# A change to a kernel

A Trainium2 kernel in Tile for eight cores. Each change is traced through the code before it is run; then its result is given, and at the end why.

## The inputs

From the reference program:

~~~python
kernel_name = 'mk_conv_attn_hybrid_d2_conv_nchw768_r4_b6fe8a'
~~~

The reference program's inputs, by name, type and shape, before any split over the cores:

~~~text
x: bfloat16 [4, 192, 16, 16]
L0_conv_w1: bfloat16 [2, 8, 24, 24]
L0_conv_b1: bfloat16 [2, 8, 24]
L0_conv_w2: bfloat16 [2, 8, 24, 24]
L0_conv_b2: bfloat16 [2, 8, 24]
L1_attn_w_qkv: bfloat16 [192, 576]
L1_attn_b_qkv: bfloat16 [576]
L1_attn_w_proj: bfloat16 [192, 192]
L1_attn_b_proj: bfloat16 [192]
L1_ffn_w_gate: bfloat16 [192, 16]
L1_ffn_expert_bias: bfloat16 [16]
L1_ffn_wg: bfloat16 [16, 192, 384]
L1_ffn_wu: bfloat16 [16, 192, 384]
L1_ffn_wd: bfloat16 [16, 384, 192]
L1_ffn_swg: bfloat16 [192, 384]
L1_ffn_swu: bfloat16 [192, 384]
L1_ffn_swd: bfloat16 [384, 192]
~~~

## The kernel

This version passes the check below.

~~~python
import ml_dtypes
import numpy as np
import concourse.bass as bass
from concourse import mybir
F32 = mybir.dt.float32
BF = mybir.dt.bfloat16
FP = mybir.dt.float16
ALU = mybir.AluOpType
ACT = mybir.ActivationFunctionType
AX = mybir.AxisListType
LAM = 0.01
MODES = ((0, 64), (64, 128), (112, 144))
def input_shard_spec():
    return {"x": (("core_a", "core_b"), None, None, None)}
def _dft():
    j = np.arange(16)
    mh, mw = np.repeat(j, 16), np.tile(j, 16)
    kh, kw = np.repeat(j, 9), np.tile(np.arange(9), 16)
    ph = 2 * np.pi * ((np.outer(kh, mh) + np.outer(kw, mw)) % 16) / 16
    wt = np.where((kw == 0) | (kw == 8), 1.0, 2.0)[:, None]
    fr, fi = np.cos(ph) / 16, -np.sin(ph) / 16
    gr, gi = wt * np.cos(ph) / 16, -wt * np.sin(ph) / 16
    ft = np.concatenate([fr, fi], 0).T.reshape(128, 2, 288)
    g = np.stack([gr, gi], 0).reshape(2, 144, 64, 4).transpose(0, 1, 3, 2)
    gt = np.zeros((128, 3, 4, 64))
    for k, (m0, m1) in enumerate(MODES):
        n = m1 - m0
        for r in range(2):
            gt[r * n : r * n + n, k] = g[r, m0:m1]
            if k == 2:
                gt[r * n : r * n + MODES[1][1] - m0, k] = 0.0
    return ft.reshape(128, 576).astype(np.float16), gt.reshape(128, 768).astype(np.float16)
def _consts():
    c = np.zeros((128, 340), np.float32)
    c[:, 0:128] = np.eye(128)
    for b in range(4):
        c[24 * b : 24 * b + 24, 128 + 24 * b : 152 + 24 * b] = 1.0
    c[:, 224:320] = -c[:, 128:224]
    c[:, 320:336] = np.arange(16)
    c[:, 336:340] = np.repeat(np.eye(4), 32, axis=0)
    return c.astype(ml_dtypes.bfloat16)
SEL = 1024
def _dispatch_consts():
    return (np.triu(np.ones((128, 128)), 1) - SEL * np.eye(128)).astype(np.float16)
SEGS = (
    (0, 0, 0, 0, 128, 0),
    (1, 2, 3, 64, 192, 0),
    (0, 1, 1, 64, 192, 0),
    (1, 1, 2, 0, 128, 0),
    (1, 0, 0, 128, 192, 0),
    (1, 0, 1, 0, 64, 64),
    (0, 2, 2, 128, 192, 0),
    (0, 2, 3, 0, 64, 64),
)
def kernel(tc, ins, outs):
    nc = tc.nc
    PE, V, A, G, S = nc.tensor, nc.vector, nc.scalar, nc.gpsimd, nc.sync
    ET = mybir.EngineType
    out = outs[0]
    ft_np, g_np = _dft()
    ft_d = nc.inline_tensor(ft_np, name="ft_const")
    g_d = nc.inline_tensor(g_np, name="g_const")
    c_d = nc.inline_tensor(_consts(), name="b_const")
    e_d = nc.inline_tensor(_dispatch_consts(), name="d_const")
    with tc.sbuf_pool(name="main", bufs=1) as sb, tc.sbuf_pool(name="wk", bufs=2) as wk, tc.psum_pool(name="ps", bufs=6) as ps, tc.psum_pool(name="pf", bufs=1) as pf:
        def bank(shape, dt, name):
            return ps.tile(shape, dt, name=name, tag="bank")
        bankA = pf.tile([128, 512], F32, name="bankA")
        bankB = pf.tile([128, 512], F32, name="bankB")
        xr = sb.tile([128, 2, 192], BF, name="xr")
        ft = sb.tile([128, 2, 288], FP, name="ft")
        cst = sb.tile([128, 340], BF, name="cst")
        w1p = sb.tile([96, 4, 24], BF, name="w1p")
        w2p = sb.tile([96, 4, 24], BF, name="w2p")
        w1bd = sb.tile([97, 3, 2, 96], BF, name="w1bd")
        w2bd = sb.tile([97, 3, 2, 96], BF, name="w2bd")
        gc = sb.tile([128, 3, 4, 64], FP, name="gc")
        wqkv = sb.tile([97, 2, 576], BF, name="wqkv")
        wpA = sb.tile([128, 192], BF, name="wpA")
        wpB = sb.tile([65, 192], BF, name="wpB")
        wgt = sb.tile([64, 3, 16], BF, name="wgt")
        ebr = sb.tile([128, 16], BF, name="ebr")
        row = lambda ap: ap.rearrange("(u f) -> u f", u=1)
        S.dma_start(out=ft[:], in_=ft_d[:, :].rearrange("p (q k) -> p q k", q=2))
        A.dma_start(out=xr[:], in_=ins["x"].rearrange("b c h w -> (b c h w)").rearrange("(p q c) -> p q c", p=128, q=2))
        with nc.allow_non_contiguous_dma("small"):
            S.dma_start(out=w1p[:], in_=ins["L0_conv_w1"].rearrange("r (h n) i o -> (n i) (r h) o", h=2))
            S.dma_start(out=cst[:], in_=c_d[:, :])
            S.dma_start(out=w2p[:], in_=ins["L0_conv_w2"].rearrange("r (h n) i o -> (n i) (r h) o", h=2))
        S.dma_start(out=w1bd[96:97, 1:3, :, :].rearrange("u r h p -> u (r h p)"), in_=row(ins["L0_conv_b1"].rearrange("r n o -> (r n o)")))
        S.dma_start(out=w2bd[96:97, 1:3, :, :].rearrange("u r h p -> u (r h p)"), in_=row(ins["L0_conv_b2"].rearrange("r n o -> (r n o)")))
        cum = sb.tile([128, 128], FP, name="cum")
        wsgu = sb.tile([128, 1152], BF, name="wsgu")
        wsd = sb.tile([128, 3, 192], BF, name="wsd")
        wgu = sb.tile([128, 16, 3, 384], BF, name="wgu")
        wda = sb.tile([128, 16, 576], BF, name="wda")
        ogu = sb.tile([128, 8, 3, 384], BF, name="ogu")
        oda = sb.tile([128, 8, 576], BF, name="oda")
        def load_gu(k, u):
            src = ins["L1_ffn_" + ("wg", "wu")[u]][4 * k : 4 * k + 4]
            S.dma_start(out=wgu[64 * u : 64 * u + 64, 4 * k : 4 * k + 4].rearrange("p e q f -> p e (q f)"), in_=src.rearrange("e (p q) f -> p e (q f)", q=3))
        def load_d(k):
            S.dma_start(out=wda[:, 4 * k : 4 * k + 4, :], in_=ins["L1_ffn_wd"][4 * k : 4 * k + 4].rearrange("e (p q) f -> p e (q f)", p=128))
        load_gu(0, 0)
        S.dma_start(out=gc[:], in_=g_d[:, :].rearrange("p (k i g) -> p k i g", k=3, i=4))
        S.dma_start(out=wqkv[0:96], in_=ins["L1_attn_w_qkv"].rearrange("(p q) f -> p q f", q=2))
        S.dma_start(out=wqkv[96:97, 0, :], in_=row(ins["L1_attn_b_qkv"]))
        load_gu(0, 1)
        S.dma_start(out=wpA[:], in_=ins["L1_attn_w_proj"][0:128, :])
        S.dma_start(out=wpB[0:64], in_=ins["L1_attn_w_proj"][128:192, :])
        S.dma_start(out=wpB[64:65, :], in_=row(ins["L1_attn_b_proj"]))
        load_d(0)
        S.dma_start(out=wgt[:], in_=ins["L1_ffn_w_gate"].rearrange("(p q) f -> p q f", q=3))
        S.dma_start(out=ebr[:], in_=row(ins["L1_ffn_expert_bias"]).to_broadcast([128, 16]))
        load_gu(1, 0)
        S.dma_start(out=cum[:], in_=e_d[:, :])
        S.dma_start(out=wsgu[0:64], in_=ins["L1_ffn_swg"].rearrange("(p q) f -> p (q f)", p=64))
        S.dma_start(out=wsgu[64:128], in_=ins["L1_ffn_swu"].rearrange("(p q) f -> p (q f)", p=64))
        S.dma_start(out=wsd[:], in_=ins["L1_ffn_swd"].rearrange("(p q) f -> p q f", p=128))
        load_gu(1, 1)
        for k in (2, 3):
            load_gu(k, 0)
            load_gu(k, 1)
        for k in (1, 2, 3):
            load_d(k)
        ident, iota = cst[:, 0:128], cst[:, 320:336]
        mine = [sb.tile([96, 128], BF, name=f"mine{q}") for q in range(2)]
        with tc.manual_schedule(engines={ET.PE, ET.Activation, ET.DVE, ET.Pool}):
            wz = sb.tile([128, 256], FP, name="wz")
            V.memset(wz[:], 0.0)
            scratch = [bankB]
            def spin(cols):
                while cols > 0:
                    n = min(256, cols)
                    PE.matmul(scratch[0][:, 0:n], wz[:, 0:128], wz[:, 0:n], start=True, stop=True)
                    cols -= n
            nlam = sb.tile([128, 1], F32, name="nlam")
            eps5 = sb.tile([128, 1], F32, name="eps5")
            dmy = sb.tile([1, 8], F32, name="dmy")
            V.memset(eps5[:], 1e-5)
            V.memset(nlam[:], -LAM)
            A.activation(dmy[0:1, 0:1], eps5[0:1, :], ACT.Sqrt)
            vhalf = V.snap(V.partition_id() % 2)
            xs = [sb.tile([97, 288], FP, name=f"xs{h}") for h in range(2)]
            o1s = [sb.tile([97, 288], FP, name=f"o1s{h}") for h in range(2)]
            for h in range(2):
                G.memset(xs[h][96:97, :], 1.0)
            for h in range(2):
                G.memset(o1s[h][96:97, 0:144], 1.0)
            o2s = [sb.tile([128, 192], FP, name=f"o2s{k}") for k in range(3)]
            hT = sb.tile([97, 2, 256], FP, name="hT")
            oTA = sb.tile([128, 128], FP, name="oTA")
            oTB = sb.tile([65, 128], FP, name="oTB")
            G.memset(hT[96:97, 0, :], 1.0)
            G.memset(oTB[64:65, :], 1.0)
            vs = sb.tile([128, 2, 12, 17], FP, name="vs")
            G.memset(vs[:, :, :, 16:17], 1.0)
            identh = sb.tile([128, 128], FP, name="identh")
            blk = lambda ap: ap.rearrange("p (b o) -> p b o", b=4)
            msk, nmsk = blk(cst[0:96, 128:224]), blk(cst[0:96, 224:320])
            bcw = lambda w, r, h: w[:, 2 * r + h, :].unsqueeze(1).to_broadcast([96, 4, 24])
            for h in range(2):
                for r in range(2):
                    V.tensor_tensor(out=blk(w1bd[0:96, 2 * r, h, :]), in0=bcw(w1p, r, h), in1=msk, op=ALU.mult)
                G.tensor_tensor(out=blk(w1bd[0:96, 1, h, :]), in0=bcw(w1p, 1, h), in1=nmsk, op=ALU.mult)
            for h in range(2):
                for r in range(2):
                    G.tensor_tensor(out=blk(w2bd[0:96, 1 + r, h, :]), in0=bcw(w2p, r, h), in1=msk, op=ALU.mult)
                G.tensor_tensor(out=blk(w2bd[0:96, 0, h, :]), in0=bcw(w2p, 1, h), in1=nmsk, op=ALU.mult)
            nidt = sb.tile([128, 128], BF, name="nidt")
            nident = nidt[:, :]
            wqk = sb.tile([97, 2, 832], BF, name="wqk")
            for q in range(2):
                kk = 97 - q
                G.memset(wqk[0:kk, q, :], 0.0)
                G.tensor_copy(wqk[0:kk, q, 0:768].rearrange("p (h d) -> p h d", d=32)[:, :, 0:16], wqkv[0:kk, q, 0:384].rearrange("p (h d) -> p h d", d=16))
            G.tensor_scalar_mul(nident, ident, -1.0)
            qk = sb.tile([128, 4, 384], FP, name="qk")
            spin(3072)
            xps = [bank([96, 288], F32, f"xps{h}") for h in range(2)]
            for h in range(2):
                for q in range(2):
                    PE.matmul(xps[h][:], xr[:, q, 96 * h : 96 * h + 96], ft[:, q, :], start=(q == 0), stop=(q == 1))
            A.copy(xs[0][0:96, :], xps[0][:])
            V.tensor_copy(xs[1][0:96, :], xps[1][:])
            V.tensor_copy(identh[:], ident)
            o1ps = [bank([96, 288], F32, f"o1ps{h}") for h in range(2)]
            for h in range(2):
                PE.matmul(o1ps[h][:, 0:144], w1bd[0:97, 1, h, :], xs[h][0:97, 144:288], start=True, stop=False, skip_group_check=True)
                PE.matmul(o1ps[h][:, 144:288], w1bd[0:97, 2, h, :], xs[h][0:97, 0:144], start=False, stop=False, skip_group_check=True)
                PE.matmul(o1ps[h][:], w1bd[0:96, 0, h, :], xs[h][0:96, :], start=False, stop=True, skip_group_check=True)
            A.activation(o1s[0][0:96, :], o1ps[0][:], ACT.Relu)
            V.tensor_scalar_max(o1s[1][0:96, :], o1ps[1][:], 0.0)
            tps = bankA[:, 0:384].rearrange("p (s c) -> p s c", s=2)
            tdst = lambda s: tps[s[5] : s[5] + s[4] - s[3], s[0], :].rearrange("p (g j) -> p j g", j=3)[:, s[1], :]
            for n, sg in enumerate(SEGS):
                PE.matmul(tdst(sg), xr[:, sg[2] % 2, sg[3] : sg[4]], ident.rearrange("p (g a) -> p a g", a=2)[:, sg[2] // 2, :], start=(n == 0), stop=False, skip_group_check=True)
            o2ps = [bank([2 * (m1 - m0), 192], F32, f"o2ps{k}") for k, (m0, m1) in enumerate(MODES)]
            for k, (m0, m1) in enumerate(MODES):
                n = m1 - m0
                for h in range(2):
                    for c in range(2):
                        for r in range(2):
                            kk = 97 - c
                            PE.matmul(
                                o2ps[k][n * r : n * r + n, 96 * h : 96 * h + 96], o1s[h][0:kk, 144 * c + m0 : 144 * c + m1], w2bd[0:kk, 1 + r - c, h, :],
                                start=(h == 0 and c == 0), stop=(h == 1 and c == 1), skip_group_check=True, tile_position=(0, n * r),
                            )
            tb = wk.tile([128, 192], FP, name="ssb")
            tcc = wk.tile([128, 192], FP, name="ssc")
            ta = [wk.tile([128, 192], F32, name=f"ssa{k}") for k in range(2)]
            V.tensor_scalar_min(ta[0][:], o2ps[0][:], -LAM)
            V.scalar_tensor_tensor(out=o2s[0][:], in0=o2ps[0][:], scalar=LAM, in1=ta[0][:], op0=ALU.max, op1=ALU.add)
            A.activation(tb[:], o2ps[1][:], ACT.Relu, bias=nlam[:])
            A.activation(tcc[:], o2ps[1][:], ACT.Relu, bias=nlam[:], scale=-1.0)
            V.tensor_scalar_min(ta[1][0:64, :], o2ps[2][:], -LAM)
            V.tensor_sub(o2s[1][:], tb[:], tcc[:])
            V.scalar_tensor_tensor(out=o2s[2][0:64, :], in0=o2ps[2][:], scalar=LAM, in1=ta[1][0:64, :], op0=ALU.max, op1=ALU.add)
            spin(768)
            for k, (m0, m1) in enumerate(MODES):
                for n, sg in enumerate(SEGS):
                    kk = 2 * (m1 - m0)
                    PE.matmul(tdst(sg), o2s[k][0:kk, sg[3] : sg[4]], gc[0:kk, k, sg[2], :], start=False, stop=(k == 2 and n == 7), skip_group_check=True)
            st = wk.tile([128, 2, 6], F32, name="st")
            mv = wk.tile([128, 2, 2], F32, name="mv")
            hn = sb.tile([128, 2, 192], FP, name="hn")
            src = [tps[:, bass.ds(vhalf, 1), :], tps[:, bass.ds(1 - vhalf, 1), :]]
            for s in range(2):
                V.bn_stats(out=st[:, s, :], in_=src[s].rearrange("p a c -> p (a c)"))
            rs = wk.tile([128, 2, 1], F32, name="rs1")
            for s in range(2):
                V.bn_aggr(out=mv[:, s, :], in_=st[:, s, :])
                A.activation(rs[:, s, :], mv[:, s, 1:2], ACT.Sqrt, bias=eps5[:])
            A.activation(dmy[0:1, 1:2], eps5[0:1, :], ACT.Exp)
            for i in range(2):
                V.reciprocal(rs[:, i, :], rs[:, i, :])
            for i in range(2):
                V.tensor_scalar(out=hn[:, i : i + 1, :], in0=src[i], scalar1=mv[:, i, 0:1], scalar2=rs[:, i, 0:1], op0=ALU.subtract, op1=ALU.mult)
            thi = sb.tile([128, 192], FP, name="thi")
            tlo = sb.tile([128, 192], FP, name="tlo")
            spin(3072)
            hTp = [bank([96, 256], FP, f"hTp{q}") for q in range(2)]
            for i in range(2):
                for q in range(2):
                    PE.transpose(hTp[q][:, 128 * i : 128 * i + 128], hn[:, i, :].rearrange("p (c q) -> p q c", q=2)[:, q, :], identh[:])
            V.tensor_copy(hT[0:96, 0, :], hTp[0][:])
            A.copy(hT[0:96, 1, :], hTp[1][:])
            V.tensor_copy(thi[:].unsqueeze(1), src[0])
            V.tensor_sub(tlo[:].unsqueeze(1), src[0], thi[:].unsqueeze(1))
            spin(512)
            scratch[0] = bankB[:, 256:512]
            h0 = (0, 4, 8, 10)
            win = lambda chunk, kk, col: wqk[0:kk, chunk, 2 * col : 2 * col + 128]
            def project(t, parts):
                for c0, c1, engine in parts:
                    xp = bank([128, c1 - c0], F32, f"qk{t}{c0}")
                    for d0, d1, col in ((0, 128, 0), (128, 384, 192)):
                        if d0 >= c0 and d1 <= c1:
                            dst = xp[:, d0 - c0 : d1 - c0]
                            PE.matmul(dst, win(0, 97, col + 16 * h0[t]), hT[0:97, 0, 0 : d1 - d0], start=(d0 == c0), stop=False, skip_group_check=True)
                            PE.matmul(dst, win(1, 96, col + 16 * h0[t]), hT[0:96, 1, 0 : d1 - d0], start=False, stop=(d1 == c1), skip_group_check=True)
                    (A.copy if engine is A else V.tensor_copy)(qk[:, t, c0:c1], xp[:])
            for t in range(2):
                project(t, ((128, 384, A), (0, 128, V)))
            project(2, ((0, 384, V),))
            qs, ks = qk[:, :, 0:128], qk[:, :, 128:384]
            units = [(i, 0, 1, i, 4 + i) for i in range(4)] + [(i, 2, 3, 8 + i, 10 + i) for i in range(2)]
            mx = sb.tile([128, 12], BF, name="mx")
            stp, pt = {}, {}
            def score_t(us):
                for u in us:
                    stp[u] = bank([128, 2, 2, 128], F32, f"stp{u}")
                    pt[u] = wk.tile([128, 2, 2, 128], BF, name="pt", bufs=6)
                for a in range(2):
                    for kc in range(2):
                        for u in us:
                            score_block(stp[u][:], u, a, kc, start=(a == 0 and kc == 0))
                for u in us:
                    A.activation(pt[u][:], stp[u][:], ACT.Exp, scale=0.25)
            def score_block(dst, u, a, kc, start):
                t, p0 = units[u][1 + a], 32 * units[u][0]
                PE.matmul(
                    dst[:, a, kc, :], ks[p0 : p0 + 16, t, 128 * kc : 128 * kc + 128], qs[p0 : p0 + 16, t, :],
                    start=start, stop=(a == 1 and kc == 1), skip_group_check=True, tile_position=(p0, 0),
                )
            def shifted(u):
                rows, cols = bankA[:, :].rearrange("p (a k) -> p a k", a=2), bankA[:, :].rearrange("p (a k t) -> p a k t", a=2, k=2)
                for a in range(2):
                    i, t, p0 = units[u][0], units[u][1 + a], 32 * units[u][0]
                    PE.matmul(rows[:, a, :], qs[p0 : p0 + 16, t, :], ks[p0 : p0 + 16, t, :], start=True, stop=True, tile_position=(p0, 0))
                V.tensor_reduce(out=mx[:, 2 * u : 2 * u + 2], in_=rows, axis=AX.X, op=ALU.max)
                for a in range(2):
                    PE.matmul(
                        cols[:, a, :, :], mx[:, 2 * u + a : 2 * u + a + 1].to_broadcast([128, 128]), nident.unsqueeze(1).to_broadcast([128, 2, 128]),
                        start=(a == 0), stop=False, skip_group_check=True,
                    )
                for a in range(2):
                    for kc in range(2):
                        score_block(cols, u, a, kc, start=False)
                A.activation(pt[u][:], cols, ACT.Exp, scale=0.25)
            def weighted(us):
                for u in us:
                    for a in range(2):
                        h = units[u][3 + a]
                        for kc in range(2):
                            PE.matmul(ops[h // 8][:, h % 8, :], pt[u][:, a, kc, :], vs[:, kc, h, :], start=(kc == 0), stop=(kc == 1))
            sq = sb.tile([128, 4, 384], BF, name="sq")
            nm = wk.tile([128, 1], BF, name="nm")
            nmx = wk.tile([1, 1], F32, name="nmx")
            safe = wk.tile([1, 1], mybir.dt.int32, name="safe")
            score_t((0, 1, 2, 3))
            for t in range(2):
                G.tensor_tensor(out=sq[:, t, :], in0=qk[:, t, :], in1=qk[:, t, :], op=ALU.mult)
            V.tensor_tensor(out=sq[:, 2, :], in0=qk[:, 2, :], in1=qk[:, 2, :], op=ALU.mult)
            project(3, ((0, 384, V),))
            V.tensor_tensor(out=sq[:, 3, :], in0=qk[:, 3, :], in1=qk[:, 3, :], op=ALU.mult)
            iom, ioo = sb.tile([128, 32], FP, name="iom"), sb.tile([128, 256], FP, name="ioo")
            jobs, ones = sb.tile([128, 8, 16], FP, name="jobs"), sb.tile([128, 16], FP, name="ones")
            G.iota(iom[:], [[1, 32]], base=-SEL, channel_multiplier=0, allow_small_or_imprecise_dtypes=True)
            G.iota(ioo[:], [[1, 256]], base=32 - SEL, channel_multiplier=0, allow_small_or_imprecise_dtypes=True)
            G.iota(jobs[:], [[1, 8], [0, 16]], base=0, channel_multiplier=0, allow_small_or_imprecise_dtypes=True)
            G.memset(ones[:], 1.0)
            vps = bank([128, 2, 192], F32, "vps")
            for s in range(2):
                PE.matmul(vps[:, s, :], hT[0:97, 0, 128 * s : 128 * s + 128], wqkv[0:97, 0, 384:576], start=True, stop=False)
                PE.matmul(vps[:, s, :], hT[0:96, 1, 128 * s : 128 * s + 128], wqkv[0:96, 1, 384:576], start=False, stop=True)
            V.tensor_copy(vs[:, :, :, 0:16], vps[:].rearrange("p s (h d) -> p s h d", h=12))
            spin(512)
            score_t((4, 5))
            ops = [bankB[:, 0:136].rearrange("p (h d) -> p h d", h=8), None]
            npb = bank([128, 512], F32, "nps")
            nps = npb[:, 0:48].rearrange("p (n h) -> p n h", n=12)
            for n in range(12):
                PE.matmul(nps[:, n, :], sq[:, n // 3, 128 * (n % 3) : 128 * (n % 3) + 128], cst[:, 336:340], start=(n == 0), stop=(n == 11), skip_group_check=True)
            V.tensor_reduce(out=nm[:], in_=npb[:, 0:48], axis=AX.X, op=ALU.max)
            ops[1] = bank([128, 4, 17], F32, "opsB")
            weighted((0,))
            nmT = bank([1, 128], BF, "nmT")
            PE.transpose(nmT[:], nm[:], ident)
            scratch[0] = npb[:, 256:512]
            weighted((1, 2, 3))
            on = sb.tile([128, 12, 16], FP, name="on")
            onf = on[:].rearrange("p h d -> p (h d)")
            rec = wk.tile([128, 12, 1], F32, name="rec")
            oTp = [bank([128, 128], FP, "oTpA"), bank([64, 128], FP, "oTpB")]
            pps = bank([128, 192], F32, "pps")
            def reciprocals(part):
                V.reciprocal(rec[:, 8 * part : 8 * part + 8 - 4 * part], ops[part][:, :, 16:17])
            def normalize(part):
                h0_, n = 8 * part, 8 - 4 * part
                V.tensor_tensor(out=on[:, h0_ : h0_ + n, :], in0=ops[part][:, :, 0:16], in1=rec[:, h0_ : h0_ + n].to_broadcast([128, n, 16]), op=ALU.mult)
            def residual():
                PE.matmul(pps[:], identh[:], thi[:], start=True, stop=False)
                PE.matmul(pps[:], identh[:], tlo[:], start=False, stop=False)
            V.tensor_reduce(out=nmx[:], in_=nmT[:], axis=AX.X, op=ALU.max)
            reciprocals(0)
            V.tensor_scalar(out=safe[:], in0=nmx[:], scalar1=300.0, scalar2=None, op0=ALU.is_le)
            normalize(0)
            weighted((4,))
            residual()
            spin(256)
            weighted((5,))
            spin(384)
            PE.transpose(oTp[0][:], onf[:, 0:128], identh[:])
            reciprocals(1)
            normalize(1)
            V.tensor_copy(oTA[:], oTp[0][:])
            small = nc.values_load(safe[0:1, 0:1], min_val=0, max_val=1, skip_runtime_bounds_check_because="the result of a comparison")
            spin(192)
            PE.transpose(oTp[1][:], onf[:, 128:192], identh[:])
            V.tensor_copy(oTB[0:64, :], oTp[1][:])
            spin(128)
            PE.matmul(pps[:], oTA[:], wpA[:], start=False, stop=False)
            spin(640)
            PE.matmul(pps[:], oTB[:], wpB[:], start=False, stop=True)
            with tc.If(small < 1, preferred_fallthrough_block=False):
                for u in range(6):
                    shifted(u)
                weighted(range(6))
                for part in range(2):
                    reciprocals(part)
                    normalize(part)
                PE.transpose(oTp[0][:], onf[:, 0:128], identh[:])
                PE.transpose(oTp[1][:], onf[:, 128:192], identh[:])
                V.tensor_copy(oTA[:], oTp[0][:])
                V.tensor_copy(oTB[0:64, :], oTp[1][:])
                residual()
                PE.matmul(pps[:], oTA[:], wpA[:], start=False, stop=False)
                PE.matmul(pps[:], oTB[:], wpB[:], start=False, stop=True)
            scratch[0] = bankA
            A.activation(dmy[0:1, 2:3], eps5[0:1, :], ACT.Sqrt)
            ts = sb.tile([128, 192], FP, name="ts")
            h2 = sb.tile([128, 192], FP, name="h2")
            h2x = sb.tile([128, 3, 2, 64], FP, name="h2x")
            h2c = lambda q: h2x[:, q].rearrange("p d c -> p (d c)")
            st2 = wk.tile([128, 6], F32, name="st2")
            mv2 = wk.tile([128, 1, 2], F32, name="mv2")
            V.bn_stats(out=st2[:], in_=pps[:])
            V.bn_aggr(out=mv2[:, 0, :], in_=st2[:])
            xc = sb.tile([128, 192], FP, name="xc")
            rs2 = wk.tile([128, 1], F32, name="rs2")
            V.tensor_scalar(out=xc[:], in0=pps[:], scalar1=mv2[:, 0, 0:1], scalar2=None, op0=ALU.subtract)
            A.activation(rs2[:], mv2[:, 0, 1:2], ACT.Sqrt, bias=eps5[:])
            A.activation(dmy[0:1, 3:4], eps5[0:1, :], ACT.Silu)
            V.reciprocal(rs2[:], rs2[:])
            thirds = lambda t: t.rearrange("p (c q) -> p q c", q=3)
            V.tensor_scalar(out=h2[:], in0=xc[:], scalar1=rs2[:], scalar2=None, op0=ALU.mult)
            G.tensor_copy(h2x[:], thirds(h2[:]).unsqueeze(2).to_broadcast([128, 3, 2, 64]))
            spin(1664)
            xcT = sb.tile([64, 3, 128], FP, name="xcT")
            xcTp = bank([64, 3, 128], FP, "xcTp")
            for q in range(3):
                PE.transpose(xcTp[:, q, :], thirds(xc[:])[:, q, :], identh[:])
            V.tensor_copy(xcT[:], xcTp[:])
            h2T = sb.tile([128, 3, 128], FP, name="h2T")
            h2Tp = bank([128, 3, 128], FP, "h2Tp")
            for q in range(3):
                for d in range(2):
                    PE.transpose(h2Tp[64 * d : 64 * d + 64, q, :], thirds(h2[:])[:, q, :], identh[:], tile_position=(0, 64 * d))
            A.copy(ts[:], pps[:])
            yT = [bankB[0:96, 0:128], bankA[0:96, 0:128]]
            comb = sb.tile([128, 16], FP, name="comb")
            m8 = wk.tile([128, 8], F32, name="m8")
            i8 = wk.tile([128, 8], mybir.dt.uint32, name="i8")
            dl = wk.tile([128, 1], F32, name="dl")
            th = wk.tile([128, 1], F32, name="th")
            w2 = wk.tile([128, 2], F32, name="w2")
            oh = wk.tile([128, 2, 16], FP, name="oh")
            lpt = bank([128, 512], F32, "lps")
            lps = lpt[:, 0:16]
            V.tensor_copy(h2T[:], h2Tp[:])
            spin(128)
            for q in range(3):
                PE.matmul(lps, xcT[:, q, :], wgt[:, q, :], start=(q == 0), stop=(q == 2), skip_group_check=True)
            lg = wk.tile([128, 16], F32, name="lg")
            V.scalar_tensor_tensor(out=lg[:], in0=lps, scalar=rs2[:], in1=ebr[:], op0=ALU.mult, op1=ALU.add)
            V.max(out=m8[:], in_=lg[:])
            V.max_index(out=i8[:], in_max=m8[:], in_values=lg[:])
            V.tensor_tensor(out=oh[:], in0=iota.unsqueeze(1).to_broadcast([128, 2, 16]), in1=i8[:, 0:2].unsqueeze(2).to_broadcast([128, 2, 16]), op=ALU.is_equal)
            V.tensor_sub(dl[:], m8[:, 0:1], m8[:, 1:2])
            spin(256)
            sg_, pn = bank([128, 3, 128], F32, "gs"), bank([128, 2, 16], F32, "pn")
            hgp = {g: bank([128, 3, 128], F32, f"hgp{g}") for g in range(2)}
            su_ = bank([128, 3, 128], F32, "us")
            for m in range(3):
                for q in range(3):
                    for r, dst in ((0, sg_), (1, su_)):
                        wv = wsgu[:, :].rearrange("p (q c i) -> p q i c", q=3, i=3)
                        PE.matmul(dst[:, m, :], wv[64 * r : 64 * r + 64, q, m, :], h2T[64 * r : 64 * r + 64, q, :], start=(q == 0), stop=(q == 2), tile_position=(64 * r, 0))
            ssg = wk.tile([128, 3, 128], BF, name="ssg")
            sat = wk.tile([128, 3, 128], BF, name="sat")
            A.activation(th[:], dl[:], ACT.Tanh, scale=0.5)
            A.activation(ssg[:], sg_[:], ACT.Silu)
            for j in range(2):
                PE.matmul(pn[:, 0, :], cum[:], oh[:, j, :], start=(j == 0), stop=False, skip_group_check=True)
            for j in range(2):
                PE.matmul(pn[:, 1, :], ones[:, 0:1].to_broadcast([128, 128]), oh[:, j, :], start=False, stop=(j == 1), skip_group_check=True)
            disp = sb.tile([128, 24, 32], FP, name="disp")
            hgs = sb.tile([128, 6, 3, 128], FP, name="hgs")
            dispf = disp[:].rearrange("p e s -> p (e s)")
            def slots(g, pos, n=1):
                V.tensor_tensor(
                    out=disp[:, 4 * g : 4 * g + 4 * n, :], in0=pos[:, 0, 4 * g : 4 * g + 4 * n].unsqueeze(2).to_broadcast([128, 4 * n, 32]),
                    in1=iom[:].unsqueeze(1).to_broadcast([128, 4 * n, 32]), op=ALU.is_equal,
                )
            def copy(engine, dst, src):
                (A.copy if engine is A else V.tensor_copy)(dst, src)
            def gather(g, engine=A):
                if g not in hgp:
                    hgp[g] = bank([128, 3, 128], F32, f"hgp{g}")
                for q in range(3):
                    PE.matmul(hgp[g][:, q, :], h2c(q), dispf[:, 128 * g : 128 * g + 128], start=(q == 0), stop=(q == 2), skip_group_check=True)
                if g == 0:
                    A.copy(hgs[:, 0, 0], hgp[0][:, 0])
                    A.copy(hgs[:, 0, 1:3], hgp[0][:, 1:3])
                else:
                    copy(engine, hgs[:, g], hgp[g][:])
            x1, x2, x3, xb, xd, xo, xt = [wk.tile([128, 16], F32, name=f"x{i}") for i in range(7)]
            pnc = wk.tile([128, 2, 16], F32, name="pnc")
            eb = wk.tile([1, 8, 16], F32, name="eb")
            ef = wk.tile([1, 8], F32, name="ef")
            nb = wk.tile([1, 1], mybir.dt.int32, name="nb")
            ei = wk.tile([1, 8], mybir.dt.int32, name="ei")
            cmb0 = wk.tile([128, 16], F32, name="cmb0")
            xp2 = wk.tile([128, 2, 16], F32, name="xp2")
            os2 = wk.tile([128, 2, 1], F32, name="os2")
            slots(0, pn)
            V.tensor_copy(pnc[:], pn[:])
            V.tensor_scalar(out=x1[:], in0=pn[:, 1, :], scalar1=32.5, scalar2=None, op0=ALU.is_gt)
            slots(1, pnc)
            V.scalar_tensor_tensor(out=x2[:], in0=pnc[:, 1, :], scalar=64.5, in1=x1[:], op0=ALU.is_gt, op1=ALU.add)
            slots(2, pnc, 2)
            V.scalar_tensor_tensor(out=x3[:], in0=pnc[:, 1, :], scalar=96.5, in1=x2[:], op0=ALU.is_gt, op1=ALU.add)
            V.tensor_scalar(out=xt[:], in0=pnc[:, 0, :], scalar1=32.0 - SEL, scalar2=-2048.0, op0=ALU.is_lt, op1=ALU.mult)
            V.tensor_tensor_scan(out=xb[:], data0=ones[:], data1=x3[:], initial=0.0, op0=ALU.mult, op1=ALU.add)
            V.tensor_tensor(out=eb[:], in0=xb[0:1, :].unsqueeze(1).to_broadcast([1, 8, 16]), in1=jobs[0:1], op=ALU.is_le)
            V.tensor_sub(xd[:], xb[:], x3[:])
            V.tensor_copy(nb[:], xb[0:1, 15:16])
            V.tensor_reduce(out=ef[:], in_=eb[:], axis=AX.X, op=ALU.add)
            V.scalar_tensor_tensor(out=xo[:], in0=xd[:], scalar=32.0, in1=pnc[:, 0, :], op0=ALU.mult, op1=ALU.add)
            V.tensor_scalar_min(ei[:], ef[:], 15.0)
            V.tensor_add(xo[:], xo[:], xt[:])
            V.tensor_tensor(out=xp2[:], in0=oh[:], in1=xo[:].unsqueeze(1).to_broadcast([128, 2, 16]), op=ALU.mult)
            V.tensor_reduce(out=os2[:].rearrange("p a b -> p (a b)"), in_=xp2[:], axis=AX.X, op=ALU.add)
            dw = sb.tile([128, 24, 32], FP, name="dw")
            dwf = dw[:].rearrange("p e s -> p (e s)")
            od = wk.tile([128, 256], FP, name="od")
            ow = [wk.tile([128, 256], FP, name=f"ow{k}") for k in range(2)]
            G.tensor_scalar(out=w2[:, 0:1], in0=th[:], scalar1=0.5, scalar2=0.5, op0=ALU.mult, op1=ALU.add)
            G.tensor_scalar(out=w2[:, 1:2], in0=th[:], scalar1=-0.5, scalar2=0.5, op0=ALU.mult, op1=ALU.add)
            cmb1 = wk.tile([128, 16], F32, name="cmb1")
            for k, dst in enumerate((cmb0, cmb1)):
                G.tensor_scalar(out=dst[:], in0=oh[:, k, :], scalar1=w2[:, k : k + 1], scalar2=None, op0=ALU.mult)
            G.tensor_tensor(out=comb[:], in0=cmb0[:], in1=cmb1[:], op=ALU.add)
            def over_disp(n):
                V.tensor_scalar(out=od[:, 128 * n : 128 * n + 128], in0=ioo[:, 128 * n : 128 * n + 128], scalar1=os2[:, 0, :], scalar2=None, op0=ALU.is_equal)
                V.scalar_tensor_tensor(
                    out=dispf[:, 512 + 128 * n : 640 + 128 * n], in0=ioo[:, 128 * n : 128 * n + 128], scalar=os2[:, 1, :],
                    in1=od[:, 128 * n : 128 * n + 128], op0=ALU.is_equal, op1=ALU.add,
                )
            at, aT, yg, sgs = {}, {}, {}, {}
            pwT = sb.tile([128, 6, 128], FP, name="pwT")
            def gu(g, j):
                return wgu[:, 4 * g + j] if g < 4 else ogu[:, 4 * g + j - 16]
            def wdn(g, j):
                return wda[:, 4 * g + j] if g < 4 else oda[:, 4 * g + j - 16]
            def block_expert(j, engine):
                return nc.values_load(ei[0:1, j : j + 1], engines=(engine,), min_val=0, max_val=15, skip_runtime_bounds_check_because="a count of true comparisons, cut at 15")
            def fetch_gu(j, e):
                V.tensor_copy(ogu[:, j].rearrange("p q f -> p (q f)"), wgu[:, bass.ds(e, 1)].rearrange("p a q f -> p (a q f)"))
            def fetch_d(j, e):
                V.tensor_copy(oda[:, j], wda[:, bass.ds(e, 1)].rearrange("p a f -> p (a f)"))
            def fetch_dma(jobs):
                es = [block_expert(j, ET.SP) for j in jobs]
                for j, e in zip(jobs, es):
                    S.dma_start(out=ogu[:, j].rearrange("p q f -> p (q f)"), in_=wgu[:, bass.ds(e, 1)].rearrange("p a q f -> p (a q f)"))
                for j, e in zip(jobs, es):
                    S.dma_start(out=oda[:, j], in_=wda[:, bass.ds(e, 1)].rearrange("p a f -> p (a f)"))
            def gate_up(g):
                dst = [bankA[:, 0:384] if g in (2, 4) else bank([128, 384], F32, f"ge{g}")[:], bankB[:, 0:384] if g == 2 else bank([128, 384], F32, f"ue{g}")[:]]
                for q in range(3):
                    for j in range(4):
                        for u in range(2):
                            p = slice(64 * u, 64 * u + 64)
                            PE.matmul(
                                dst[u][32 * j : 32 * j + 32, :], hgs[p, g, q, 32 * j : 32 * j + 32], gu(g, j)[p, q, :],
                                start=(q == 0), stop=(q == 2), skip_group_check=True, tile_position=(64 * u, 32 * j),
                            )
                sgs[g] = wk.tile([128, 384], BF, name="sg", bufs=3)
                A.activation(sgs[g][:], dst[0], ACT.Silu)
                return dst[1]
            def times(g, ue):
                at[g] = wk.tile([128, 384], BF, name="at", bufs=3)
                V.tensor_tensor(out=at[g][:], in0=ue, in1=sgs[g][:], op=ALU.mult)
            def turn(g, engine=A):
                tp = bank([128, 3, 128], BF, f"tp{g}")
                for m in range(3):
                    PE.transpose(tp[:, m, :], at[g][:, m:384:3], ident)
                aT[g] = wk.tile([128, 3, 128], BF, name="aT", bufs=3)
                copy(engine, aT[g][:], tp[:])
            def down(g):
                yp = bank([128, 192], F32, f"yp{g}")
                for m in range(3):
                    for j in range(4):
                        PE.matmul(
                            yp[32 * j : 32 * j + 32, :], aT[g][:, m, 32 * j : 32 * j + 32], wdn(g, j)[:, 192 * m : 192 * m + 192],
                            start=(m == 0), stop=(m == 2), skip_group_check=True, tile_position=(0, 32 * j),
                        )
                yg[g] = wk.tile([128, 192], FP, name="yg", bufs=6)
                A.copy(yg[g][:], yp[:])
            def scatter(g, last=False):
                for q in range(2):
                    PE.matmul(yT[q], yg[g][:, 96 * q : 96 * q + 96], pwT[:, g, :], start=False, stop=last, skip_group_check=True)
            def turn_dw(gs):
                tp = bank([128, len(gs), 128], FP, "dwp")
                for i, g in enumerate(gs):
                    PE.transpose(tp[:, i, :], dwf[:, 128 * g : 128 * g + 128], identh[:])
                A.copy(pwT[:, gs[0] : gs[-1] + 1, :], tp[:])
            spin(256)
            gather(0)
            gather(1)
            sus = wk.tile([128, 3, 128], F32, name="sus")
            A.copy(sus[:], su_[:])
            u0 = gate_up(0)
            gather(2)
            gather(3)
            G.tensor_tensor(out=dw[:, 0:16, :], in0=disp[:, 0:16, :], in1=comb[:].unsqueeze(2).to_broadcast([128, 16, 32]), op=ALU.mult)
            for n in range(2):
                b = slice(128 * n, 128 * n + 128)
                for k in range(2):
                    G.tensor_scalar(out=ow[k][:, b], in0=ioo[:, b], scalar1=os2[:, k, :], scalar2=w2[:, k : k + 1], op0=ALU.is_equal, op1=ALU.mult)
                G.tensor_tensor(out=dwf[:, 512 + 128 * n : 640 + 128 * n], in0=ow[0][:, b], in1=ow[1][:, b], op=ALU.add)
                if n == 0:
                    G.tensor_tensor(out=sat[:], in0=sus[:], in1=ssg[:], op=ALU.mult)
            def over_disp(n):
                b = slice(128 * n, 128 * n + 128)
                V.tensor_scalar(out=od[:, b], in0=ioo[:, b], scalar1=os2[:, 0, :], scalar2=None, op0=ALU.is_equal)
                V.scalar_tensor_tensor(out=dispf[:, 512 + 128 * n : 640 + 128 * n], in0=ioo[:, b], scalar=os2[:, 1, :], in1=od[:, b], op0=ALU.is_equal, op1=ALU.add)
            e = {}
            def expert_reg(j):
                e[j] = block_expert(j, ET.DVE)
            u1 = gate_up(1)
            times(0, u0)
            expert_reg(0)
            over_disp(0)
            fetch_gu(0, e[0])
            expert_reg(1)
            u2 = gate_up(2)
            times(1, u1)
            turn(0)
            u3 = gate_up(3)
            fetch_gu(1, e[1])
            expert_reg(2)
            gather(4)
            turn(1)
            down(0)
            fetch_gu(2, e[2])
            expert_reg(3)
            fetch_gu(3, e[3])
            times(2, u2)
            times(3, u3)
            turn_dw((0, 1, 2, 3))
            u4 = gate_up(4)
            down(1)
            turn(2)
            fetch_d(0, e[0])
            times(4, u4)
            turn(3)
            for j in range(1, 4):
                fetch_d(j, e[j])
            for q in range(2):
                PE.matmul(yT[q], ts[:, 96 * q : 96 * q + 96], identh[:], start=True, stop=False, skip_group_check=True)
            for m in range(3):
                for q in range(2):
                    PE.matmul(yT[q], wsd[:, m, 96 * q : 96 * q + 96], sat[:, m, :], start=False, stop=False, skip_group_check=True)
            blocks = nc.values_load(nb[0:1, 0:1], min_val=0, max_val=8, skip_runtime_bounds_check_because="a sum of true comparisons over 256 routed tokens")
            turn(4, V)
            turn_dw((4,))
            scatter(0)
            scatter(1)
            down(2)
            down(3)
            down(4)
            with tc.If(blocks > 4, preferred_fallthrough_block=False):
                fetch_dma((4, 5, 6, 7))
                over_disp(1)
                gather(5)
                times(5, gate_up(5))
                turn_dw((5,))
                turn(5)
                down(5)
                scatter(5)
            scatter(2)
            scatter(3)
            scatter(4, last=True)
            V.tensor_copy(mine[0][:], yT[0])
            A.copy(mine[1][:], yT[1])
        every = [sb.tile([96, 8, 128], BF, name=f"every{q}") for q in range(2)]
        ov = out.rearrange("b (q p) h w -> q p b (h w)", q=2)
        pieces = ((0, 0, 96), (1, 0, 96))
        with tc.collective(replica_groups=[list(range(8))], shared_outs=[e[:] for e in every], sems=2) as cc:
            for i, (q, p0, p1) in enumerate(pieces):
                cc.remote_dma_broadcast_einops(every[q][p0:p1], mine[q][p0:p1], remote_sem=cc.sems[i], repeat="R p f -> S p R f")
            for i, (q, p0, p1) in enumerate(pieces):
                cc.wait_inc(cc.sems[i], 16, acquire=[every[q][p0:p1]])
        for i, (q, p0, p1) in enumerate(pieces):
            (S, A)[i % 2].dma_start(out=ov[q][p0:p1], in_=every[q][p0:p1].rearrange("p (b f) n -> p b (f n)", f=2))
~~~

## The check

Each version is built for the chip and then run in the instruction-level simulator with its race detector on. The run must end, and the outputs must be finite and agree with the reference within bounds. A version can fail by a data race, a semaphore race, a deadlock, NaN or inf, wrong values, a read of memory that it has not written, or a refusal by the build. The simulator fills memory that was never written with NaN and refuses most reads of bytes that still belong to an earlier tile. Tile gives a tile its slot at its first write; tiles of one tag take their slots in the order in which the code first writes them, while other ready work may be reordered; a deadlock over slots is found when the kernel is built. The race detector takes semaphore waits and drains, with what follows from them, as order. Queue order serves between TensorE's matmuls and transposes, except in the row-tile case below; on another engine it does not order a compute instruction's write after an earlier compute instruction's read, whatever the distance. It also counts as data races, when nothing orders them, two engines on one PSUM bank and 32-partition quadrant, reads included; two matmuls from different row tiles of one tiling mode into one bank and quadrant; and two Pool instructions in which different Q7 cores both read or both write the same 16 partitions, the cores being counted from each operand's start partition. A wait on an engine's compute instruction covers its earlier compute instructions. Most reads of SBUF or PSUM bytes last written under another tensor's name are refused, padding included.

## Change 1, to the kernel above

~~~diff
--- before.py
+++ after.py
@@ -623,11 +623,8 @@
             u4 = gate_up(4)
             down(1)
             turn(2)
-            fetch_d(0, e[0])
             times(4, u4)
             turn(3)
-            for j in range(1, 4):
-                fetch_d(j, e[j])
             for q in range(2):
                 PE.matmul(yT[q], ts[:, 96 * q : 96 * q + 96], identh[:], start=True, stop=False, skip_group_check=True)
             for m in range(3):
@@ -638,9 +635,6 @@
             turn_dw((4,))
             scatter(0)
             scatter(1)
-            down(2)
-            down(3)
-            down(4)
             with tc.If(blocks > 4, preferred_fallthrough_block=False):
                 fetch_dma((4, 5, 6, 7))
                 over_disp(1)
@@ -650,6 +644,11 @@
                 turn(5)
                 down(5)
                 scatter(5)
+            for j in range(4):
+                fetch_d(j, e[j])
+            down(2)
+            down(3)
+            down(4)
             scatter(2)
             scatter(3)
             scatter(4, last=True)
~~~

### Trace

1. Hunk 1 deletes `fetch_d(0, e[0])` after `turn(2)`, and the loop of `fetch_d(j, e[j])` for j = 1..3 after `turn(3)`. These are Vector copies from `wda` into `oda[:, 0..3]`. Hunk 2 deletes `down(2)`, `down(3)`, `down(4)` ahead of the `tc.If(blocks > 4, ...)`. Each reads `aT[g]`, takes a PSUM tile of tag "bank", and writes one `yg` tile. Hunk 3 places all four `fetch_d` calls and the three `down` calls after the If block and before `scatter(2)`. No shape, index or pool depth changes.

2. `fetch_d` first: does anyone read `oda[:, 0..3]` before it is written? `wdn(g, j)` returns `oda[:, 4*g + j - 16]` for g >= 4, so `down(4)` reads entries 0..3 and `down(5)` reads entries 4..7. Inside the If, `fetch_dma((4, 5, 6, 7))` writes 4..7. Entries 0..3 are written by the moved loop, directly before `down(2)`; `down(4)` comes two calls later. The registers `e[0..3]` come from `expert_reg`, traced well before the If on the Vector engine. The line `for j in range(4): fetch_d(j, e[j])` closes this.

3. The `yg` tiles: `yg[g] = wk.tile([128, 192], FP, name="yg", bufs=6)`. The new write order is g = 0, 1, 5, 2, 3, 4, six tiles in six slots. No reuse occurs, so `yg` imposes no wait.

4. The PSUM tag "bank" has six slots. At the If, `ue4` has been read by `times(4, u4)`, `tp2`..`tp4` by the copies in `turn`, and `dwp` by its copy. `hgp5`, `ge5`, `ue5`, `dwp`, `tp5`, `yp5` can therefore rotate through slots whose readers are all issued earlier. Moving `yp2`..`yp4` later only reduces earlier pressure.

5. The `aT` tiles: `aT[g] = wk.tile([128, 3, 128], BF, name="aT", bufs=3)` inside `turn`. Every call passes the same name and there is no separate tag, so all calls share three slots. The only readers of `aT[g]` are the matmuls of `down(g)`. By hand, in written order:
 - `turn(0)` writes slot 0 and `turn(1)` writes slot 1.
 - `down(0)` reads slot 0, and `down(1)` reads slot 1.
 - `turn(2)` writes slot 2.
 - `turn(3)` takes slot 0, released by `down(0)`.
 - `turn(4, V)` takes slot 1, released by `down(1)`.
 At this point slots 2, 0, 1 hold `aT[2]`, `aT[3]`, `aT[4]`, none of them yet read.

6. Inside the If, `turn(5)` calls `copy(engine, aT[5][:], tp[:])` with engine A, the first write of a sixth tile of this tag. Which slot can it take? It needs one of `aT[2]`, `aT[3]`, `aT[4]` to be released, and each release depends on `down(2)`, `down(3)` or `down(4)`. In the earlier text those stood before the If, so `aT[2]` was free. They now stand after it.

7. Could the scheduler pull `down(2)` ahead of the copy? The region sits under `tc.manual_schedule(engines={ET.PE, ET.Activation, ET.DVE, ET.Pool})`, which names both PE and Activation, and `down` issues on PE. A conditional block is also scheduled as one unit that outside instructions cannot enter, and `down(2)` is traced after it. Within the block, `down(5)` on PE reads `aT[5]`, so PE cannot get past `down(5)` until the Activation copy has run; that copy waits for `down(2)`, which is later on PE. The cycle is closed: copy of `aT[5]` → release of `aT[2]` → `down(2)` → end of the If → `down(5)` → copy of `aT[5]`.

8. Does it matter whether the branch is taken at run time? The slot for `aT[5]` is allotted when the kernel is built, branch included, so the cycle exists whatever `blocks` holds.

9. The other tags in the If: `at[5]` needs `at[2]`, read by `turn(2)` before the block. `sgs[5]` needs `sgs[2]`, read by `times(2, u2)` before it. Both close. `scatter(5)` and the later scatters accumulate into `yT`, whose first write has `start=True` before the If, and `last=True` stays on `scatter(4)`.

10. Weighing: reads, accumulation order and `oda` contents hold. The one fault is the slot cycle on tag "aT": three live tiles, three slots, and a fourth tile requested before any reader of the three. It is met on every schedule and before any simulation. The forecast is a slot deadlock found at the build.

Verdict before the run: it deadlocks (chance of passing: 3 in 100).

### Result

The version deadlocked.

~~~text
concourse.bass_interp.DeadlockException: Deadlock detected!
Tile aT_1112 (needed by I-1047, BassTileConditionalBlock from kernel.py::638) is waiting for a slot of tag 'aT' (without tag= or offset=, a tile's tag is its name) of pool 'wk' (bufs=3); all of that tag's slots are held by aT_1009, aT_1017, aT_1038.
If the tiles on a line above must be live at the same time, raise bufs= for their tag or give some of them another tag.
Core 0, ins I-1131, InstTensorCopy from kernel.py::532 deadlocked waiting for instruction I-1047, BassTileConditionalBlock from kernel.py::638 to start in instruction I-1131
Core 0, ins I-1132, InstTensorCopy from kernel.py::532 deadlocked waiting for instruction I-1131, InstTensorCopy from kernel.py::532 to start in instruction I-1132
Core 0, ins I-1133, InstTensorCopy from kernel.py::532 deadlocked waiting for instruction I-1132, InstTensorCopy from kernel.py::532 to start in instruction I-1133
Core 0, ins I-1136, InstMatmult from kernel.py::565 deadlocked waiting for instruction I-1047, BassTileConditionalBlock from kernel.py::638 to start in instruction I-1136
Core 0, ins I-1136, InstMatmult from kernel.py::565 deadlocked waiting for instruction I-1115, InstMatmult from kernel.py::565 to start in instruction I-1136
Core 0, ins I-1137, InstMatmult from kernel.py::565 deadlocked waiting for instruction I-1136, InstMatmult from kernel.py::565 to start in instruction I-1137
Core 0, ins I-1138, InstMatmult from kernel.py::565 deadlocked waiting for instru
~~~

## Trying a fix

Steps 5 to 7 found this fault. `aT_1112`, needed by conditional block `I-1047`, is `aT[5]`; `bufs=3` is filled by `aT_1009`, `aT_1017` and `aT_1038`, by the trace's count `aT[2]`, `aT[3]` and `aT[4]`, whose readers the change moved behind the block.

~~~diff
--- before.py
+++ after.py
@@ -557,5 +557,5 @@
                 for m in range(3):
                     PE.transpose(tp[:, m, :], at[g][:, m:384:3], ident)
-                aT[g] = wk.tile([128, 3, 128], BF, name="aT", bufs=3)
+                aT[g] = wk.tile([128, 3, 128], BF, name="aT", bufs=4)
                 copy(engine, aT[g][:], tp[:])
             def down(g):
~~~

With four slots, `aT[0]` to `aT[3]` fill them, `aT[4]` reuses the one that `down(0)` released, and `aT[5]` the one that `down(1)` released; both calls stand before the block. The cost is 768 bytes per partition, on a total of roughly 165 KiB against about 208 usable. `at`, `sg`, `yg` and the six banks still close by count. Left over is a small risk from registers `e[0..3]`, now used after the conditional. Chance of passing: 93 in 100.

The patched version passed the check.

The patched version passed, not run on a chip. It cures the fault: the block gets its slot, and the four `fetch_d` calls and three `down` calls stay behind the `If`, as the change meant. It gives up 768 bytes per partition and adds no order. The use of `e[0..3]` after the conditional also held. Moving `down(2)` alone back ahead of the `If` would free a slot too, but would undo part of the change; it was not run.

## Why change 1 failed

The rule comes from the message and from Tile's handling of a conditional block as one scheduled unit: a slot needed inside the block cannot be released by reads that come after it, since nothing from outside may enter. The moved reads cannot go ahead of the block either: by the message I-1136, a matmul of `down` at line 565, waits for I-1047 to start. Before the change, `down(2)`, `down(3)` and `down(4)` stood ahead of the `If`, so three slots were enough; moved behind it, they leave four tiles live together.

On a chip. The build stops while the instructions are being ordered, so no program exists and nothing reaches a chip.

The trace in hindsight. The forecast was right. Step 5's slot walk and step 6's question about `turn(5)` decided it.

Step 7 lays the wait for the slot on the copy alone: "that copy waits for `down(2)`". By the message the whole block I-1047 waits for the slot and has not started, and I-1136, a matmul from line 565, waits for that start. The cycle need not pass through `down(5)`.

The recount of `yg` (0, 1, 5, 2, 3, 4 in six slots) holds, as do `at` and `sgs`. The patched version passed with those depths unchanged, so no second fault was hidden behind tag 'aT' in what the check ran.

To carry over. When last readers of a rotating tile are moved past a Tile `If`, under a manual schedule, count the tiles of that tag first written before the block whose last reads come inside or after it, plus those first written inside it, against `bufs`. A tile without `tag=` shares slots by its name.
